# A change to a kernel

A Trainium2 kernel in Tile. Each change is traced through the code before it is run; then its result is given, and at the end why.

## The inputs

The reference program's inputs, by name, type and shape:

~~~text
x: float32 [4, 512, 256]
ctx_1024: float32 [4, 512, 256]
L0_attn_norm_w: float32 [2, 256]
L0_attn_in_proj_w: float32 [2, 1024, 256]
L0_attn_conv_w: float32 [2, 512, 4]
L0_attn_conv_b: float32 [2, 512]
L0_attn_x_proj_w: float32 [2, 48, 512]
L0_attn_dt_w: float32 [2, 512, 16]
L0_attn_dt_b: float32 [2, 512]
L0_attn_A_log: float32 [2, 512, 16]
L0_attn_Dp: float32 [2, 512]
L0_attn_out_w: float32 [2, 256, 512]
L0_xattn_Wq: float32 [256, 256]
L0_xattn_bq: float32 [256]
L0_xattn_Wk: float32 [256, 256]
L0_xattn_bk: float32 [256]
L0_xattn_Wv: float32 [256, 256]
L0_xattn_bv: float32 [256]
L0_xattn_Wo: float32 [256, 256]
L0_xattn_bo: float32 [256]
L0_ffn_Wg: float32 [256, 8]
L0_ffn_Wu: float32 [8, 256, 512]
L0_ffn_Wd: float32 [8, 512, 256]
L0_ffn_W1: float32 [256, 512]
L0_ffn_W2: float32 [512, 256]
~~~

## The kernel

This version passes the check below. Parts that the changes do not touch are left out, as marked.

~~~python
from contextlib import ExitStack
import numpy as np
import concourse.bass as bass
import concourse.tile as tile
from concourse import mybir
from concourse._compat import with_exitstack
from concourse.masks import make_identity
F32 = mybir.dt.float32
I32 = mybir.dt.int32
AF = mybir.ActivationFunctionType
ALU = mybir.AluOpType
AX = mybir.AxisListType
PSUM = bass.MemoryType.PSUM
P = 128
B, L, D = 4, 512, 256
KD = D // P
TB = L // P
NL = 2
EI = 512
NE = EI // P
NS = 16
RK = 16
DBC = RK + 2 * NS
KC = 4
PAD = KC - 1
BETA = 0.6
EPS = 1e-5
NH, HD = 16, 16
HS = 32
NG = NH * HS // P
QSCALE = 1.0 / float(np.sqrt(HD))
NX = 8
FF = 512
NF = FF // P
NTB = B * TB
TOP = 2
ROWS = B * L
NB = B * L * TOP // P + NX - 1
SPARE = NX
RW = D + 1
C_CW, C_CB, C_DTB, C_DP = 0, KC, KC + 1, KC + 2
NPC = KC + 3
NQ = 4
QP = P // NQ
SQ = NS // NQ
CHUNKS = (0, 104, 206, 308, 410, L)
NCH = len(CHUNKS) - 1
CW = CHUNKS[1]
CR = NQ + CHUNKS[2] - CHUNKS[1]
FIRST = [max(0, c - NQ) for c in CHUNKS[:-1]]
TURNS = ("ffhfh",) * 4 + ("fhfhf",) * 3 + ("hfhff",)
def blocks(ap):
    return ap.rearrange("(c p) f -> p c f", p=P)
@with_exitstack
def decoder_layer(
# ... lines 56 to 59 left out
    norm_w,
    in_wT,
    chan,
    a_log,
# ... lines 64 to 80 left out
):
    nc = tc.nc
    const = ctx.enter_context(tc.tile_pool(name="const", bufs=1))
    small = ctx.enter_context(tc.tile_pool(name="small", bufs=4))
    xs = const.tile([P, B, TB, D], F32, name="xs")
    ident = const.tile([P, P], F32, name="ident")
    make_identity(nc, ident)
    neghalf = const.tile([P, TB], F32, name="neghalf")
    nc.vector.memset(neghalf, -0.5)
    def inv_sqrt(var):
        ve = small.tile([P, TB], F32, name="ve")
        nc.vector.tensor_scalar_add(ve, var, EPS)
        rstd = small.tile([P, TB], F32, name="rstd")
        nc.gpsimd.tensor_tensor(rstd, ve, neghalf, ALU.pow)
        return rstd
    def layernorm(dst, src):
        mv = small.tile([P, TB, 2], F32, name="mv")
        for t in range(TB):
            st = small.tile([P, nc.vector.BN_STATS_DIM], F32, name="st")
            nc.vector.bn_stats(st, src[:, t, :])
            nc.vector.bn_aggr(mv[:, t, :], st)
        rstd = inv_sqrt(mv[:, :, 1])
        for t in range(TB):
            nc.vector.tensor_scalar(
                dst[:, t, :], src[:, t, :], mv[:, t, 0:1], rstd[:, t : t + 1], ALU.subtract, ALU.mult
            )
    def transposed(psum, dst, src, evacuate):
        for k in range(KD):
            pt = psum.tile([P, L], F32, tag="mm", name="pt")
            for t in range(TB):
                nc.tensor.transpose(pt[:, t * P : (t + 1) * P], src[:, t, k * P : (k + 1) * P], ident)
            evacuate(dst[:, k, :], pt, k)
    def by_halves(dst, pt, k):
        if k % 2 == 0:
            nc.scalar.copy(dst, pt)
        else:
            nc.vector.tensor_copy(dst, pt)
    kept = ctx.enter_context(tc.tile_pool(name="kept", bufs=1, space=bass.MemoryType.DRAM))
    kept_k = [kept.tile([NH * HS, L], F32, name=f"kept_k{b}") for b in range(B)]
    kept_q = [kept.tile([NH * HS, L], F32, name=f"kept_q{b}") for b in range(B)]
    kept_v = [kept.tile([L, NH * HS], F32, name=f"kept_v{b}") for b in range(B)]
    def to_heads(dst, src):
        for m in range(KD):
            n = P // HD
            rows = dst[m * n * HS : (m + 1) * n * HS, :].rearrange("(h r) t -> h r t", r=HS)
            nc.sync.dma_start(rows[:, :HD, :], src[:, m, :])
    rows_in = kept.tile([NX * ROWS + SPARE * P, RW], F32, name="rows_in")
    rows_out = kept.tile([NB * P + TOP * B * L, D], F32, name="rows_out")
    def queries(b, bank, new, wqs, bqs):
        xn = new([P, TB, D], "xn")
        mv = small.tile([P, TB, 2], F32, name="mv")
        for t in range(TB):
            st = small.tile([P, nc.vector.BN_STATS_DIM], F32, name="st")
# ... lines 134 to 136 left out
        low = small.tile([P, TB], F32, name="low")
        nc.vector.tensor_scalar_mul(low, mv[:, :, 0], -1.0)
        rstd = inv_sqrt(mv[:, :, 1])
        nc.gpsimd.tensor_tensor(low, low, rstd, ALU.mult)
        yield True
        for t in range(TB):
            nc.scalar.activation(
                xn[:, t, :], xs[:, b, t, :], AF.Identity, bias=low[:, t : t + 1], scale=rstd[:, t : t + 1]
            )
        yield True
# ... lines 147 to 155 left out
        for m in range(KD):
# ... lines 157 to 161 left out
            yield True
            nc.scalar.activation(qs[:, m, :], pq, AF.Identity, bias=bqs[:, m : m + 1], scale=QSCALE)
            yield False
        to_heads(kept_q[b], qs)
        yield False
    def chained(*steps):
        for s in steps:
            yield from s
    late = ctx.enter_context(tc.tile_pool(name="late", bufs=1))
    late2 = ctx.enter_context(tc.tile_pool(name="late2", bufs=2))
    with ExitStack() as ph:
        hold = ph.enter_context(tc.tile_pool(name="ssm_hold", bufs=1))
        wp = ph.enter_context(tc.tile_pool(name="ssm_w", bufs=1))
        wp2 = ph.enter_context(tc.tile_pool(name="ssm_w2", bufs=2))
        dram = ph.enter_context(tc.tile_pool(name="ssm_dram", bufs=2, space=bass.MemoryType.DRAM))
        pre1 = ph.enter_context(tc.tile_pool(name="ssm_pre1", bufs=1))
        pre2 = ph.enter_context(tc.tile_pool(name="ssm_pre2", bufs=2))
        ring6 = ph.enter_context(tc.tile_pool(name="ssm_ring6", bufs=6))
        pre6 = ph.enter_context(tc.tile_pool(name="ssm_pre6", bufs=6))
        ring2 = ph.enter_context(tc.tile_pool(name="ssm_ring2", bufs=2))
        ring3 = ph.enter_context(tc.tile_pool(name="ssm_ring3", bufs=3))
        ps_beta = ph.enter_context(tc.tile_pool(name="ssm_ps_beta", bufs=1, space=PSUM))
        ps_v = ph.enter_context(tc.tile_pool(name="ssm_ps_v", bufs=1, space=PSUM))
        ps_vf = ph.enter_context(tc.tile_pool(name="ssm_ps_vf", bufs=1, space=PSUM))
        ps_y = ph.enter_context(tc.tile_pool(name="ssm_ps_y", bufs=1, space=PSUM))
        ps = ph.enter_context(tc.tile_pool(name="ssm_ps", bufs=2, space=PSUM))
        ph.enter_context(tc.manual_schedule())
        joined = hold.tile([P, QP], F32, name="joined")
# ... lines 190 to 192 left out
        beta = ps_beta.tile([P, 2, L], F32, name="beta")
        nc.vector.memset(beta, BETA)
        nc.vector.memset(beta[:, :, 0:1], 0.0)
        decays = [hold.tile([P, 2, L], F32, name=f"decay{i}") for i in range(4)]
        for dA in decays:
            nc.vector.memset(dA[:, :, 0:1], 0.0)
        xpads = [hold.tile([P, PAD + L], F32, name=f"xpad{i}") for i in range(2)]
        for t in xpads:
            nc.vector.memset(t[:, 0:PAD], 0.0)
        nothing = hold.tile([P, RW], F32, name="nothing")
        nc.gpsimd.memset(nothing, 0.0)
        def emptied(r, step=8 * P):
            nc.sync.dma_start(
                rows_in[r : r + step, :].rearrange("(p j) d -> p j d", p=P),
                nothing.unsqueeze(1).to_broadcast([P, step // P, RW]),
            )
            return r + step
        power = hold.tile([P, 2, CW], F32, name="power")
        far = hold.tile([P, 2, NQ], F32, name="far")
        carried = hold.tile([P, NQ, P], F32, name="carried")
        nc.gpsimd.memset(carried, 0.0)
        firsts = hold.tile([P, NCH, NQ], F32, name="firsts")
        band = hold.tile([P, NCH, NQ, CW], F32, name="band")
        def powers():
            seed = pre1.tile([P, 2, L], F32, tag="w", name="seed")
# ... lines 218 to 221 left out
            run = pre1.tile([P, 2, L], F32, tag="ln", name="run")
# ... lines 223 to 235 left out
        one = hold.tile([P, D], F32, name="one")
        nc.gpsimd.memset(one[:1], 1.0)
        def rows_between():
            for i, tables in enumerate((kept_k, kept_q)):
                for dst in tables:
                    for c in range(0, L, D):
                        rows = dst.rearrange("(h r) t -> r h t", r=HS)[HD:, :, c : c + D]
                        if i == 0:
                            nc.sync.dma_start(rows[:1], one[:1].unsqueeze(1).to_broadcast([1, NH, D]))
                        n = HD - 1 + i
                        nc.sync.dma_start(
                            rows[1 - i :], nothing[:n, :D].unsqueeze(1).to_broadcast([n, NH, D])
                        )
                        yield
        def banded(first=False):
            for c in range(NCH):
# ... lines 252 to 261 left out
                for r in range(NQ):
                    nc.scalar.activation(
                        band[:CR, c, r, :w], power[:CR, min(c, 1), :w], AF.Copy, scale=firsts[:CR, c, r : r + 1]
                    )
                yield
        weights = {}
        def load_weights(l):
            nw = wp.tile([P, KD], F32, name="nw")
            nc.sync.dma_start(nw, norm_w[l].rearrange("(k p) -> p k", p=P), allow_slow_non_contiguous=True)
            inw = [None, None]
            inw[0] = wp.tile([P, KD, EI], F32, name="inw0")
            nc.sync.dma_start(inw[0], blocks(in_wT[l])[:, :, :EI])
            chn = wp.tile([P, NE, NPC], F32, name="chn")
            nc.sync.dma_start(chn, blocks(chan[l]))
            xpw = wp.tile([P, NE, DBC], F32, name="xpw")
            nc.sync.dma_start(xpw, blocks(xp_wT[l]))
            dtw = wp.tile([RK, EI], F32, name="dtw")
            nc.sync.dma_start(dtw, dt_wT[l])
            scaleA = wp2.tile([P, NE, NQ, SQ], F32, name="scaleA")
            nc.sync.dma_start(scaleA, a_log[l])
            nc.scalar.activation(scaleA, scaleA, AF.Exp)
            taps = wp.tile([P, NE, KC, P], F32, name="taps")
            diagD = wp2.tile([P, NE, P], F32, name="diagD")
            weights[l] = nw, inw, chn, xpw, dtw, [], scaleA, taps, diagD
        def load_others(l):
            outw = late.tile([P, NE, D], F32, name="outw")
            nc.sync.dma_start(outw, blocks(out_wT[l]))
            weights[l][5].append(outw)
            weights[l][1][1] = wp.tile([P, KD, EI], F32, name="inw1")
            nc.sync.dma_start(weights[l][1][1], blocks(in_wT[l])[:, :, EI:])
        def diagonals(l):
            chn, taps, diagD = weights[l][2], *weights[l][7:]
            def scaled(dst, column):
                if l == 0:
                    nc.gpsimd.tensor_scalar(dst, ident, column, None, ALU.mult)
                else:
                    nc.scalar.activation(dst, ident, AF.Copy, scale=column)
            for e in range(NE):
                for k in range(KC):
                    scaled(taps[:, e, k, :], chn[:, e, C_CW + k : C_CW + k + 1])
                scaled(diagD[:, e, :], chn[:, e, C_DP : C_DP + 1])
        made = {}
        stored = set()
        def bank(name):
            return ps.tile([P, L], F32, tag="mm", name=name)
        def inner(l, half, xnT, m):
            pp = bank("pp")
            for k in range(KD):
                nc.tensor.matmul(
                    pp,
                    weights[l][1][half][:, k, m * P : (m + 1) * P],
                    xnT[:, k, :],
                    start=(k == 0),
                    stop=(k == KD - 1),
                )
            return pp
        def spread(s, n):
            _, Cs, rows = made[s][3]
            Cs[n] = ring6.tile([P, L], F32, name="Cs")
            for q in range(NQ):
                r = RK + NS + q * SQ + n
                nc.sync.dma_start(Cs[n][q * QP : (q + 1) * QP], rows[r : r + 1, :].partition_broadcast(QP))
        def prologue(l, b, gated=None):
            cur = xs[:, b]
            if l == 0:
                xt = pre1.tile([P, TB, D], F32, tag="u", name="xt")
                nc.sync.dma_start(xt, blocks(x[b]))
            if b == 0:
                load_weights(l)
            nw, inw, chn, xpw, dtw, _, scaleA, taps, diagD = weights[l]
            if l == 0:
                mv = small.tile([P, TB, 2], F32, name="mv")
                for t in range(TB):
                    st = small.tile([P, nc.vector.BN_STATS_DIM], F32, name="st")
                    nc.vector.bn_stats(st, xt[:, t, :])
                    nc.vector.bn_aggr(mv[:, t, :], st)
                low = small.tile([P, TB], F32, name="low")
                nc.vector.tensor_scalar_mul(low, mv[:, :, 0], -1.0)
                rstd = inv_sqrt(mv[:, :, 1])
                rms = small.tile([P, TB], F32, name="rms")
                nc.gpsimd.tensor_tensor(rms, rstd, rstd, ALU.mult)
                nc.gpsimd.tensor_tensor(rms, rms, mv[:, :, 1], ALU.mult)
                nc.gpsimd.tensor_scalar(rms, rms, EPS, None, ALU.add)
                nc.gpsimd.tensor_tensor(rms, rms, neghalf, ALU.pow)
                nc.gpsimd.tensor_tensor(low, low, rstd, ALU.mult)
                both = small.tile([P, TB, 2], F32, name="both")
                nc.gpsimd.tensor_tensor(both[:, :, 0], rstd, rms, ALU.mult)
                nc.gpsimd.tensor_tensor(both[:, :, 1], low, rms, ALU.mult)
                yield
                if b == 0:
                    diagonals(l)
                xn = pre1.tile([P, TB, D], F32, tag="big", name="xn")
                for t in range(TB):
                    nc.scalar.activation(
                        xn[:, t, :], xt[:, t, :], AF.Identity, bias=both[:, t, 1:2], scale=both[:, t, 0:1]
                    )
                yield
            else:
                if b == 0:
                    diagonals(l)
                ssq = small.tile([P, TB], F32, name="ssq")
                xn = pre1.tile([P, TB, D], F32, tag="big", name="xn")
                for t in range(TB):
                    nc.scalar.activation(
                        xn[:, t, :], cur[:, t, :], AF.Square, scale=float(D) ** -0.5, accum_out=ssq[:, t : t + 1]
                    )
                yield
                yield
                rstd = small.tile([P, TB], F32, name="rstd")
                nc.gpsimd.tensor_scalar(rstd, ssq, EPS, None, ALU.add)
                nc.gpsimd.tensor_tensor(rstd, rstd, neghalf, ALU.pow)
                yield
                for t in range(TB):
                    nc.scalar.activation(xn[:, t, :], cur[:, t, :], AF.Copy, scale=rstd[:, t : t + 1])
                yield
                yield
            def gate(e):
                pz = inner(gated[0], 1, made[gated][4], e)
                yield
                nc.scalar.activation(gates_of(gated)[e // 2][:, e % 2, :], pz, AF.Silu)
            if gated is not None:
                yield from gate(0)
            xnT = pre2.tile([P, KD, L], F32, name="xnT")
# ... lines 385 to 389 left out
            yield
            for k in range(KD):
                nc.scalar.activation(xnT[:, k, :], pts[k], AF.Copy, scale=nw[:, k : k + 1])
            if l == 0:
                for t in range(TB):
                    nc.scalar.activation(
                        cur[:, t, :], xt[:, t, :], AF.Identity, bias=low[:, t : t + 1], scale=rstd[:, t : t + 1]
                    )
            xb = []
            for i in range(2):
                pps = []
# ... lines 401 to 405 left out
                for j in range(2):
# ... lines 407 to 415 left out
                        )
                        if k % 2 == 1:
                            yield
                    xb.append(pre6.tile([P, L], F32, name="xb"))
                    nc.scalar.activation(xb[e], pcs[j], AF.Silu, bias=chn[:, e, C_CB : C_CB + 1])
                    if gated is not None and e > 0:
                        yield from gate(e)
            pd = bank("pd")
# ... lines 424 to 428 left out
            dbc = pre1.tile([DBC, L], F32, name="dbc")
            nc.scalar.copy(dbc, pd[:DBC, :])
            rows = dram.tile([DBC, L], F32, name="rows")
            nc.sync.dma_start(rows, dbc)
            Bs = pre2.tile([P, SQ - 1, L], F32, name="Bs")
# ... lines 434 to 437 left out
            wide = dram.tile([2, EI, L], F32, name="wide")
# ... lines 439 to 443 left out
            def steps_of(i):
                for j in range(2):
                    e = 2 * i + j
                    pas[e] = bank("pa")
                    nc.tensor.matmul(pas[e], dtw[:, e * P : (e + 1) * P], dbc[:RK, :], start=True, stop=True)
# ... lines 449 to 460 left out
            for i in range(2):
                big = pre1.tile([P, 2, L], F32, name="big")
                u = pre1.tile([P, 2, L], F32, name="u")
                for j in range(2):
                    bias = chn[:, 2 * i + j, C_DTB : C_DTB + 1]
                    nc.scalar.activation(u[:, j, :], pas[2 * i + j], AF.Abs, bias=bias)
                    nc.scalar.activation(big[:, j, :], pas[2 * i + j], AF.Relu, bias=bias)
                    if j == 0:
                        yield
                nc.scalar.activation(u, u, AF.Exp, scale=-1.0)
                yield
                sums = [bank("sum") for _ in range(2)]
                def added(t, first=False, last=False):
                    for j in range(2):
                        nc.tensor.matmul(sums[j], ident, t[:, j, :], start=first, stop=last)
                if i == 0:
                    ways = carried.rearrange("p c (d q) -> p c d q", q=QP)
# ... lines 478 to 485 left out
                w = pre1.tile([P, 2, L], F32, name="w")
                nc.scalar.activation(w, u, AF.Identity, bias=1.0)
                added(big, first=True)
                added(u)
                ln = pre1.tile([P, 2, L], F32, name="ln")
                nc.scalar.activation(ln, w, AF.Ln)
                yield
                nc.scalar.activation(w, w, AF.Identity, bias=1.0, scale=-1.0)
                added(ln)
                yield
                added(w, last=True)
                yield True
                for j in range(2):
                    nc.vector.tensor_tensor(w[:, j, :], sums[j], xb[2 * i + j], ALU.mult)
                    nc.scalar.mul(ln[:, j, :], sums[j], -1.0)
                for k, t in ((1, w), (0, ln)):
                    nc.sync.dma_start(blocks(wide[k, 2 * i * P : (2 * i + 2) * P, :]), t)
                stored.update(((l, b), e, q) for e in (2 * i, 2 * i + 1) for q in (0, 2))
                yield
                dxT = pre2.tile([P, NCH, 2 * P], F32, name="dxT")
# ... lines 506 to 523 left out
                for c in range(NCH - 1):
                    k = CW if c == 0 else CR
                    nc.tensor.matmul(
                        pt[:, 2 * P :], carried[:k, c, :], dxT[:k, c, :], start=(c == 0), stop=(c == NCH - 2)
# ... lines 528 to 535 left out
        def gates_of(s):
            l, b = s
            if made[s][0] is None:
                made[s][0] = [late2.tile([P, 2, L], F32, name="z") for _ in range(2)]
            return made[s][0]
        def gates(s):
            for e in range(NE):
                pz = inner(s[0], 1, made[s][4], e)
                yield
                nc.scalar.activation(gates_of(s)[e // 2][:, e % 2, :], pz, AF.Silu)
        steps = [(l, b) for l in range(NL) for b in range(B)]
        pairs = [(s, e, q) for s in steps for e in range(NE) for q in (0, 2)]
        units = []
        for i in range(len(pairs)):
            ns, js = iter(range(1, SQ)), iter(((0,), (1,)))
            units += [(i, next(ns), (0, 1)) if c == "f" else (i, 0, next(js)) for c in TURNS[i % len(TURNS)]]
        per = len(TURNS[0])
        groups = [u for u, (i, n, js) in enumerate(units) if 0 in js]
        wholes = [u for u in groups if units[u][1] > 0]
        copies = {}
        def copied(i):
            s, e, q = pairs[i]
            wide = made[s][2]
            copies[i] = {}
            for k, name in ((1, "dxs"), (0, "deltas")):
                t = ring2.tile([P, 2, L], F32, name=name)
                src = wide[k, e * P + q * QP : e * P + (q + 2) * QP, :].rearrange("(a p) t -> p a t", a=2)
                for r in range(NQ):
                    nc.sync.dma_start(t[r * QP : (r + 1) * QP], src)
                copies[i][k] = t
        entering = {}
        decaying = {}
        def decayed(u):
            i, n, js = units[u]
            s, e, q = pairs[i]
            dA = decays[groups.index(u) % len(decays)]
            decaying[i, n] = dA
            for j in range(2):
                nc.scalar.activation(
                    dA[:, j, 1:], copies[i][0][:, j, 1:], AF.Exp, scale=weights[s[0]][6][:, e, q + j, n : n + 1]
                )
        def driven(u):
            i, n, js = units[u]
            Bs = made[pairs[i][0]][3][0]
            m = ring3.tile([P, 2, L], F32, name="m")
            nc.gpsimd.tensor_tensor(m, copies[i][1], Bs[:, n - 1, :].unsqueeze(1).to_broadcast([P, 2, L]), ALU.mult)
            entering[u] = m
        ys = {}
        projections = []
        left = []
        filtering = {}
        def filtered(u):
            i, n, (j,) = units[u]
            s, e, q = pairs[i]
            v = ps_vf.tile([P, L], F32, name="vf")
            first = e % 2 * P + (q + j) * QP
            for c in range(NCH):
                k = CW if c == 0 else CR
                for r in range(NQ):
                    nc.tensor.matmul(
                        v[r * QP : (r + 1) * QP, CHUNKS[c] : CHUNKS[c + 1]],
                        made[s][5][e // 2][:k, c, first : first + QP],
                        band[:k, c, r, : CHUNKS[c + 1] - CHUNKS[c]],
                        start=True,
                        stop=True,
                    )
            filtering[u] = v
        def scanned(u):
            i, n, js = units[u]
            dA = decaying[i, n][:, js[0] : js[-1] + 1, :]
            if n == 0:
                v = filtering.pop(u)
                h = ring3.tile([P, L], F32, name="hh")
                nc.vector.tensor_tensor_scan(h, dA[:, 0, :], v, 0.0, ALU.mult, ALU.add)
                return h.unsqueeze(1)
            v = ps_v.tile([P, 2, L], F32, name="v")
            nc.vector.tensor_tensor_scan(
                v.rearrange("p n t -> p (n t)"),
                beta.rearrange("p n t -> p (n t)"),
                entering.pop(u).rearrange("p n t -> p (n t)"),
                0.0,
                ALU.mult,
                ALU.add,
            )
            h = ring3.tile([P, 2, L], F32, name="h")
            nc.vector.tensor_tensor_scan(
                h.rearrange("p n t -> p (n t)"),
                dA.rearrange("p n t -> p (n t)"),
                v.rearrange("p n t -> p (n t)"),
                0.0,
                ALU.mult,
                ALU.add,
            )
            return h
        def weighted(u, h):
            i, n, js = units[u]
            Cs = made[pairs[i][0]][3][1]
            nc.gpsimd.tensor_tensor(h, h, Cs[n].unsqueeze(1).to_broadcast([P, len(js), L]), ALU.mult)
            return h
        def summed(u, *hcs):
            i, n, js = units[u]
            s, e, q = pairs[i]
            if (s, e) not in ys:
                ys[s, e] = ps_y.tile([P, L], F32, name="y")
                xb = made[s][1]
                nc.tensor.matmul(
                    ys[s, e], weights[s[0]][8][:, e, :], xb[e], start=True, stop=False
                )
            for j in range(2):
                nc.tensor.matmul(
                    ys[s, e][(q + j) * QP : (q + j + 1) * QP, :],
                    joined,
                    hcs[j],
                    start=False,
                    stop=(u % per == per - 1),
                )
        def finished(s, e):
            l, b = s
            z = made[s][0]
            gated = z[e // 2][:, e % 2, :]
            nc.vector.tensor_tensor(gated, ys.pop((s, e)), gated, ALU.mult)
            if e < NE - 1:
                return
            made.pop(s)
            if s == steps[-1]:
                left.extend((z, weights[l][5][0]))
            else:
                projections.append(projected(s, z))
        def projected(s, z):
            l, b = s
            outw = weights[l][5][0]
            if l == NL - 1:
                xt = pre1.tile([P, TB, D], F32, tag="w", name="xt")
                nc.sync.dma_start(xt, blocks(x[b]))
            for t in range(0, TB, 2):
                po = ps.tile([P, 2, D], F32, tag="mm", name="po")
# ... lines 672 to 680 left out
                yield
                cur = xs[:, b, t : t + 2, :]
                nc.vector.tensor_tensor(cur, cur, po, ALU.add)
                if l == NL - 1:
                    nc.gpsimd.tensor_tensor(cur, cur, xt[:, t : t + 2, :], ALU.add)
            yield
        DOUBLE = (8, 23, 38), (8, 13, 18, 23, 30, 33, 38)
        ready = set()
        AHEAD = 2
        LEAD = 3
        background = prologue(*steps[0])
        next(background)
        powers()
        load_others(0)
        while pairs[1] not in stored:
            next(background)
        copied(0)
        copied(1)
        for _ in banded(True):
            pass
        for u in wholes[:AHEAD]:
            driven(u)
        while (steps[0], 0) not in ready:
            next(background)
        for n in (0, 3):
            spread(steps[0], n)
        for u in groups[:LEAD]:
            decayed(u)
        owed = []
        pending = []
        empty = 0
        fillers = rows_between()
        def kept_from():
            wqk = wp.tile([P, KD, EI], F32, name="inw0")
            nc.sync.dma_start(wqk[:, :, :D], blocks(wqT))
            nc.sync.dma_start(wqk[:, :, D:], blocks(wkT))
            bqs = wp.tile([P, KD], F32, name="nw")
            nc.sync.dma_start(bqs, bq)
            nc.scalar.mul(bqs, bqs, QSCALE)
            bks = small.tile([P, KD], F32, name="bks")
            nc.sync.dma_start(bks, bk)
            room = wp.tile([P, NE, KC, P], F32, name="taps").rearrange("p e k q -> p (e k q)")
            wv = room[:, : KD * D].rearrange("p (k d) -> p k d", k=KD)
            nc.sync.dma_start(wv, blocks(wvT))
            vs = room[:, KD * D :].rearrange("p (i h r) -> p i h r", i=3, r=HS)
            nc.gpsimd.memset(vs, 0.0)
# ... lines 727 to 729 left out
            def context(b):
                pool, tag = ((pre1, "ln"), (pre2, "Bs"), (pre1, "ln"), (pre2, "dxT"))[b]
                cTs.append(pool.tile([P, KD, L], F32, tag=tag, name="cT"))
                nc.sync.dma_start(cTs[b], blocks(ctxT[b]))
            context(0)
            context(1)
            for b in range(B):
                cT = cTs[b]
                if b < B - 1:
                    for later in queries(
                        b, bank, lambda shape, name: pre1.tile(shape, F32, tag=where[name], name=name), wqk, bqs
                    ):
                        if later:
                            yield
                else:
                    yield
                ks = pre2.tile([P, KD, L], F32, tag="xnT", name="ks")
                for m in range(KD):
# ... lines 748 to 756 left out
                    yield
                    nc.scalar.activation(ks[:, m, :], pk, AF.Identity, bias=bks[:, m : m + 1])
                to_heads(kept_k[b], ks)
                for t in range(0, TB, 2):
                    pv = ps.tile([P, 2, D], F32, tag="mm", name="pv")
# ... lines 762 to 779 left out
        for u, (i, n, js) in enumerate(units):
            s, e, q = pairs[i]
            if u % 16 == 15 and empty < NX * ROWS + SPARE * P:
                empty = emptied(empty)
            if u % 16 == 7:
                next(fillers, None)
            if u % per == 0 and (e, q) == (0, 0):
                k = steps.index(s)
                if k == 0:
                    background = chained(background, prologue(*steps[1], s))
                    foreground = None
                else:
                    for _ in background:
                        pass
                    if s == (1, 0):
                        load_others(1)
                    if k + 1 < len(steps):
                        background, foreground = prologue(*steps[k + 1], s), None
                    else:
                        background, foreground = kept_from(), gates(s)
                slot = 0
            if u in groups and groups.index(u) + LEAD < len(groups):
                later = groups[groups.index(u) + LEAD]
                i2 = units[later][0]
                if later % per == 0 and i2 + 1 < len(pairs):
                    while pairs[i2 + 1] not in stored:
                        next(background)
                    copied(i2 + 1)
                owed.append(later)
            between = units[u - 1][1:] == (0, (0,))
            while owed and not between and (n > 0 or 0 in js):
                decayed(owed.pop())
            if n > 0 and wholes.index(u) + AHEAD < len(wholes):
                driven(wholes[wholes.index(u) + AHEAD])
            if u % per == 2 and q == 0 and u > per:
                finished(*pairs[i - 1][:2])
            h = scanned(u)
            if projections:
                if (n > 0 or 0 in js) and next(projections[0], s) is s:
                    projections.pop()
            elif slot > 1 and foreground is not None:
                if next(foreground, s) is s:
                    foreground = None
            early = n == 0 and js == (0,)
            hc = weighted(u, h)
            def filters():
                if u + 2 < len(units) and units[u + 2][1] == 0:
                    s2, e2 = pairs[units[u + 2][0]][:2]
                    while (s2, e2 // 2) not in ready:
                        next(background)
                    filtered(u + 2)
            def sums():
                while pending and slot % (2 * per) != 1:
                    summed(*pending.pop(0))
            if early:
                filters()
                sums()
                half = hc[:, 0, :]
            else:
                if n > 0:
                    filters()
                if 0 < slot <= 6 or not projections and foreground is None:
                    held = next(background, None)
                    if held is None and not projections and (
                        n > 0 and (k == 0 and slot < 20 or k == len(steps) - 1 or units[(u + 1) % len(units)][1] > 0) or slot in DOUBLE[k < len(steps) - 1]
                    ):
                        next(background, None)
                sums()
                if n == 0:
                    filters()
                pending.append((u, hc[:, 0, :], hc[:, 1, :]) if n > 0 else (u, half, hc[:, 0, :]))
            if k + 1 < len(steps) and slot in (36, 38):
                spread(steps[k + 1], 0 if slot == 36 else 3)
            if slot == 36 and k + 1 < len(steps):
                bands = banded()
            if slot >= 36 and k + 1 < len(steps):
                for _ in range(2):
                    next(bands, None)
            slot += 1
        for _ in background:
            pass
        for sum_of in pending:
            summed(*sum_of)
        finished(*pairs[-1][:2])
    route = ctx.enter_context(tc.tile_pool(name="route", bufs=1))
    route2 = ctx.enter_context(tc.tile_pool(name="route2", bufs=2))
    dram = ctx.enter_context(tc.tile_pool(name="tables", bufs=1, space=bass.MemoryType.DRAM))
    wgs = route.tile([P, KD, NX], F32, name="wgs")
    ties_to = route.tile([P, NX, NX], F32, name="ties_to")
# ... lines 869 to 878 left out
    every = route.tile([P, P], F32, name="every")
    nc.gpsimd.memset(every, 1.0)
    lower = route.tile([P, P], F32, name="lower")
# ... lines 882 to 890 left out
    region = route.tile([P, NX], F32, name="region")
    nc.gpsimd.iota(region, pattern=[[ROWS, NX]], base=1, channel_multiplier=0, allow_small_or_imprecise_dtypes=True)
    chain = route.tile([P, NX, TB], F32, name="chain")
    nc.gpsimd.memset(chain, 1.0)
    nc.gpsimd.memset(chain[:, :, 0:1], 0.0)
    full = route.tile([P, NTB], F32, name="full")
    nc.gpsimd.iota(full, pattern=[[P, NTB]], base=0, channel_multiplier=0, allow_small_or_imprecise_dtypes=True)
    nth = route.tile([P, NB], F32, name="nth")
    nc.gpsimd.iota(nth, pattern=[[1, NB]], base=0, channel_multiplier=0, allow_small_or_imprecise_dtypes=True)
    own = route.tile([P, NB], F32, name="own")
    nc.gpsimd.iota(own, pattern=[[0, NB]], base=0, channel_multiplier=1, allow_small_or_imprecise_dtypes=True)
    unread = route.tile([P, NB], F32, name="unread")
    nc.gpsimd.iota(unread, pattern=[[P, NB]], base=0, channel_multiplier=1, allow_small_or_imprecise_dtypes=True)
    result = route.tile([P, TOP, NTB], F32, name="result")
# ... lines 905 to 911 left out
    def apart(sent, others):
        for o in others:
            tc.declare_no_dep(sent, o, reason="rows of their own")
        others.append(sent)
    def behind(reader, writers):
        for w in writers:
            tc.add_manual_dep(
                reader,
                w.name,
                mybir.DependencyInfo(mybir.DependencyClass.Sync, mybir.DependencyReason.DATA),
                reason="rows of any of them",
            )
    scatters = []
    xnTs = [route.tile([P, KD, L], F32, name=f"xnT{b}") for b in range(B)]
    sel = route.tile([P, B, TB, NX], F32, name="sel")
    rank = route.tile([P, B, TB, NX], F32, name="rank")
    place = route.tile([P, B, TB, NX], F32, name="place")
    portion = route.tile([P, B, TB, 2], F32, name="portion")
    counts = [route.tile([P, NX], F32, name=f"counts{b}") for b in range(B + 1)]
    nc.vector.memset(counts[0], 0.0)
    def routed(b, bank):
        one = [P, TB, NX]
        two = [P, TB, NX, NX]
        row = [route2.tile([P, TB, RW], F32, name=f"row{c}") for c in range(TOP)]
# ... lines 936 to 938 left out
        mv = small.tile([P, TB, 2], F32, name="mv")
        for t in range(TB):
            st = small.tile([P, nc.vector.BN_STATS_DIM], F32, name="st")
            nc.vector.bn_stats(st, xs[:, b, t, :])
            nc.vector.bn_aggr(mv[:, t, :], st)
            yield False
        rstd = inv_sqrt(mv[:, :, 1])
        yield False
        for t in range(TB):
            nc.vector.tensor_scalar(
                xn[:, t, :], xs[:, b, t, :], mv[:, t, 0:1], rstd[:, t : t + 1], ALU.subtract, ALU.mult
            )
            if t % 2 == 1:
# ... lines 952 to 972 left out
        stat = small.tile([P, TB], F32, name="stat")
        prob = small.tile(one, F32, name="prob")
# ... lines 975 to 983 left out
        ahead = route2.tile(two, F32, name="ahead")
        ties = route2.tile(two, F32, name="ties")
# ... lines 986 to 1002 left out
        tot = small.tile([P, NX, TB], F32, name="tot")
        nc.vector.tensor_copy(tot, pc[:, n : 2 * n].rearrange("p (t e) -> p e t", e=NX))
        run = small.tile([P, NX, TB], F32, name="run")
# ... lines 1006 to 1026 left out
        pl = small.tile([P, 2, TB], F32, name="pl")
# ... lines 1028 to 1030 left out
        at = small.tile([P, 2, TB], I32, name="at")
# ... lines 1032 to 1043 left out
        share = small.tile(one, F32, name="share")
# ... lines 1045 to 1048 left out
        hit = small.tile(one, F32, name="hit")
        for c in range(2):
# ... lines 1051 to 1053 left out
            yield False
    def together(*steps):
        steps = list(steps)
        while steps:
            for s in list(steps):
                if next(s, steps) is steps:
                    steps.remove(s)
    att_act = ctx.enter_context(tc.tile_pool(name="att_act", bufs=2))
    att_w = ctx.enter_context(tc.tile_pool(name="att_w", bufs=1))
    wo = att_w.tile([P, KD, D], F32, name="wo")
    up = att_w.tile([P, KD, FF], F32, name="up")
    dn = att_w.tile([P, NF, D], F32, name="dn")
    bos = att_w.tile([P, D], F32, name="bos")
    def projected(b, un, bank, ts=range(TB)):
        for t in ts:
# ... lines 1069 to 1074 left out
            rec = small.tile([P, NH], F32, name="rec")
            nc.vector.reciprocal(rec, heads[:, :, HD])
            on = att_act.tile([P, NH, HD], F32, name="on")
# ... lines 1078 to 1084 left out
            oT = att_act.tile([P, KD, P], F32, name="oT")
# ... lines 1086 to 1093 left out
    with ExitStack() as ph:
        wp = ph.enter_context(tc.tile_pool(name="att_hold", bufs=1))
        ring = ph.enter_context(tc.tile_pool(name="att_ring", bufs=2))
        exps = ph.enter_context(tc.tile_pool(name="att_exp", bufs=5))
        ps = ph.enter_context(tc.tile_pool(name="att_ps", bufs=3, space=PSUM))
        ps_o = ph.enter_context(tc.tile_pool(name="att_ps_o", bufs=1, space=PSUM))
        ph.enter_context(tc.manual_schedule())
        qpads = [wp.tile([P, NG, L], F32, name=f"qpad{i}") for i in range(2)]
        kpads = [wp.tile([P, NG, L], F32, name=f"kpad{i}") for i in range(2)]
        vpads = [wp.tile([P, TB, NH, HS], F32, name=f"vpad{i}") for i in range(2)]
        def fetched(b):
            for g in range(NG):
                for dst, src in ((kpads[b % 2], kept_k[b]), (qpads[b % 2], kept_q[b])):
                    nc.sync.dma_start(dst[:, g, :], src[g * P : (g + 1) * P, :])
            nc.sync.dma_start(vpads[b % 2].rearrange("p t h d -> p t (h d)"), blocks(kept_v[b]))
        fetched(0)
        tops = []
        for i in range(2):
            t = wp.tile([P, TB, P], F32, name=f"tops{i}")
            nc.vector.memset(t, 0.0)
            tops.append(t)
        bvs = wp.tile([P, KD], F32, name="bvs")
        nc.sync.dma_start(bvs, bv)
        nc.sync.dma_start(wo, blocks(woT))
        nc.sync.dma_start(bos, bo.partition_broadcast(P))
        wqs = wp.tile([P, KD, D], F32, name="wqs")
        nc.sync.dma_start(wqs, blocks(wqT))
        bqs = wp.tile([P, KD], F32, name="bqs")
        nc.sync.dma_start(bqs, bq)
        xt = ring.tile([P, TB, D], F32, tag="wide", name="xt")
        nc.sync.dma_start(xt, blocks(x[B - 1]))
        nc.sync.dma_start(wgs, blocks(wg))
        nc.sync.dma_start(up, blocks(w1))
        nc.sync.dma_start(dn, blocks(w2))
        nc.scalar.mul(bqs, bqs, QSCALE)
        def bank(name):
            return ps_o.tile([P, L], F32, tag="mm", name=name)
        LEAD = 10
        lowered = {}
        def flipped(u):
            b, g = divmod(u, NG)
            pt = bank("pt")
            for t in range(TB):
                nc.tensor.transpose(pt[:, t * P : (t + 1) * P], tops[u % 2][:, t, :], ident)
            yield True
            q = ring.tile([P, L], F32, name="q")
            nc.vector.tensor_tensor(q, qpads[b % 2][:, g, :], pt, ALU.add)
            lowered[u] = q
            yield False
        def values(u, kb, o, at):
            b, g = divmod(u, NG)
            for j in range(4):
                nc.tensor.matmul(
                    o[j * HS : (j + 1) * HS, :],
                    vpads[b % 2][:, kb, 4 * g + j, :],
                    at[j // 2][:, j % 2, :],
                    start=(kb == 0),
                    stop=(kb == TB - 1),
                )
        def completed():
            z, outw = left
            cur = xs[:, B - 1]
            for t in range(TB):
                po = bank("po")
# ... lines 1158 to 1165 left out
                yield True
                nc.vector.tensor_tensor(cur[:, t, :], cur[:, t, :], po[:, :D], ALU.add)
                if t == TB - 1:
                    nc.gpsimd.tensor_tensor(cur, cur, xt, ALU.add)
                yield False
        def biased():
            wide = ring.tile([P, KD, P], F32, name="wide_bv")
            nc.scalar.copy(wide, bvs.unsqueeze(2).to_broadcast([P, KD, P]))
            pb = bank("pb")
            for k in range(KD):
                nc.tensor.matmul(pb[:, :D], wide[:, k, :], wo[:, k, :], start=(k == 0), stop=(k == KD - 1))
            yield True
            nc.vector.tensor_tensor(bos, bos, pb[:, :D], ALU.add)
            yield False
        held = None
        between = chained(
            completed(),
            biased(),
            queries(B - 1, bank, lambda shape, name: ring.tile(shape, F32, tag="wide", name=name), wqs, bqs),
        )
        un, outs, at = {}, {}, {}
        n = B * NG * 8
        for s in range(-LEAD, n + 2):
# ... lines 1189 to 1191 left out
            if k == 2 and g == 0 and 0 <= b < B:
                un[b] = att_act.tile([P, NG, L], F32, name="un")
                if b > 0:
                    for _ in between:
                        held = None
                    between = chained(projected(b - 1, un[b - 1], bank), routed(b - 1, bank))
            if k == 2 and g == 1 and 0 <= b:
                if b + 1 < B:
                    fetched(b + 1)
# ... lines 1201 to 1204 left out
            if here:
                for h in (1 - hp,) if ahead else (1, 0)[: 2 - 2 * hp]:
                    sT = ps.tile([P, 2, L], F32, tag="pair", name="sT")
# ... lines 1208 to 1211 left out
            if ahead:
# ... lines 1213 to 1215 left out
                for h in (hp,) if here else (0, 1)[: 2 - 2 * hp]:
                    sc = ps.tile([P, 2, L], F32, tag="pair", name="sc")
# ... lines 1218 to 1223 left out
            for o, l, m in mms:
                nc.tensor.matmul(o, l, m, start=True, stop=True)
            if held is not None:
                next(held, None)
                held = None
# ... lines 1229 to 1233 left out
            for h, sT in sTs:
                a = exps.tile([P, 2, L], F32, name="at")
# ... lines 1236 to 1242 left out
            if k % 2 == 1:
                u3, k3 = divmod(s - 3, 8)
                if u3 >= 0:
                    if k3 == 0:
                        outs[u3] = ps_o.tile([P, L], F32, tag="o", name="o")
# ... lines 1248 to 1253 left out
    with ExitStack() as ph:
        hold = ph.enter_context(tc.tile_pool(name="ffn_hold", bufs=1))
        act2 = ph.enter_context(tc.tile_pool(name="ffn_act2", bufs=2))
        act6 = ph.enter_context(tc.tile_pool(name="ffn_act6", bufs=6))
        ps = ph.enter_context(tc.tile_pool(name="ffn_ps", bufs=2, space=PSUM))
        ph.enter_context(tc.manual_schedule())
        wus = hold.tile([P, KD, NX * FF], F32, name="wus")
        wds = hold.tile([P, NF, NX * D], F32, name="wds")
# ... lines 1262 to 1264 left out
        def shared(b):
            hT = act2.tile([P, NF, L], F32, name="hT")
            for f in range(NF):
                pu = ps.tile([P, L], F32, tag="up", name="pu")
# ... lines 1269 to 1278 left out
            for t in range(TB):
                pw = ps.tile([P, L], F32, tag="down", name="pw")
# ... lines 1281 to 1291 left out
        def placed():
            wide = [P, NX, NTB]
            begun = hold.tile(wide, F32, name="begun")
# ... lines 1295 to 1297 left out
            nblk = hold.tile([P, NX], F32, name="nblk")
            nc.vector.tensor_reduce(nblk, begun, AX.X, ALU.add)
            last = hold.tile([P, NX], F32, name="last")
            nc.vector.tensor_tensor_scan(last, every[:, :NX], nblk, 0.0, ALU.mult, ALU.add)
            past = hold.tile([P, NB, NX], F32, name="past")
# ... lines 1303 to 1308 left out
            whose = hold.tile([P, NB], F32, name="whose")
            nc.vector.tensor_reduce(whose, past, AX.X, ALU.add)
            which = hold.tile([1, NB], I32, name="which")
            nc.vector.tensor_scalar(which, whose[0:1], float(NX - 1), None, ALU.min)
            nc.vector.tensor_tensor(past, past, nblk.unsqueeze(1).to_broadcast([P, NB, NX]), ALU.mult)
            done = hold.tile([P, NB], F32, name="done")
# ... lines 1315 to 1317 left out
            source = hold.tile([P, NB], I32, name="source")
# ... lines 1319 to 1321 left out
        def bank(name):
            return ps.tile([P, L], F32, tag=next(turns), name=name)
# ... lines 1324 to 1332 left out
        def fetch(i):
            got[i] = act6.tile([P, RW], F32, name="xg")
            came = nc.gpsimd.indirect_dma_start(
                got[i],
                None,
                rows_in,
                bass.IndirectOffsetOnAxis(source[:, i : i + 1], 0),
                bounds_check=NX * ROWS + SPARE * P - 1,
            )
            if i == 0:
                behind(came.ins, scatters)
        def turn(i):
            xg = got.pop(i)
            pt = ps.tile([P, L], F32, tag="turn", name="pt")
            for k in range(KD):
                nc.tensor.transpose(pt[:, k * P : (k + 1) * P], xg[:, k * P : (k + 1) * P], ident)
            targets[i] = act6.tile([P, 1], I32, name="target")
            nc.vector.tensor_tensor(targets[i], xg[:, D : D + 1], unread[:, i : i + 1], ALU.max)
            turned[i] = act2.tile([P, D], F32, name="xgT")
            nc.vector.tensor_copy(turned[i], pt[:, :D])
        def rise(i):
            experts[i] = nc.tensor.value_load(which[0:1, i : i + 1], min_val=0, max_val=NX - 1)
            xgT = turned.pop(i)
            pu = ps.tile([P, L], F32, tag="up", name="pu")
# ... lines 1357 to 1364 left out
            risen[i] = act2.tile([P, FF], F32, name="h")
            nc.scalar.activation(risen[i], pu, AF.Gelu)
        def flip(i):
            h = risen.pop(i)
            pf = ps.tile([P, L], F32, tag="flip", name="pf")
            for f in range(NF):
                nc.tensor.transpose(pf[:, f * P : (f + 1) * P], h[:, f * P : (f + 1) * P], ident)
            flipped[i] = act2.tile([P, FF], F32, name="hgT")
            nc.vector.tensor_copy(flipped[i], pf)
        def fall(i):
            hgT = flipped.pop(i)
            e = experts.pop(i)
            pw = ps.tile([P, L], F32, tag="down", name="pw")
# ... lines 1378 to 1385 left out
            yg = act2.tile([P, D], F32, name="yg")
# ... lines 1387 to 1416 left out
        def combined(b):
            for c in range(TOP):
                for t in range(TB):
                    xt = xs[:, b, t, :]
                    nc.vector.scalar_tensor_tensor(
                        xt, came[b, c][:, t, :], portion[:, b, t, c : c + 1], xt, ALU.mult, ALU.add
                    )
                    yield
        def sent(b, ts=TB):
            for t in range(0, TB, ts):
                nc.sync.dma_start(blocks(out[b])[:, t : t + ts, :], xs[:, b, t : t + ts, :])
# ... lines 1428 to 1477 left out
def kernel(**inputs):
# ... lines 1479 to 1482 left out
    for name, a in _arranged({k: np.asarray(v) for k, v in inputs.items()}).items():
        a = np.ascontiguousarray(a)
        arrays[f"in_{name}_dram"] = a
        args.append(nc.dram_tensor(f"in_{name}_dram", a.shape, mybir.dt.from_np(a.dtype), kind="ExternalInput").ap())
    args.append(nc.dram_tensor("out_0_dram", (B, L, D), F32, kind="ExternalOutput").ap())
# ... lines 1488 to 1492 left out
~~~

## The check

Each version is built for the chip and then run in the instruction-level simulator with its race detector on. The run must end, and the outputs must be finite and agree with the reference within bounds. A version can fail by a data race, a semaphore race, a deadlock, NaN or inf, wrong values, a read of memory that it has not written, or a refusal by the build. The simulator fills memory that was never written with NaN and refuses most reads of bytes that still belong to an earlier tile. Tile gives a tile its slot at its first write; tiles of one tag take their slots in the order in which the code first writes them, while other ready work may be reordered; a deadlock over slots is found when the kernel is built.

## Change 1, to the kernel above

~~~diff
--- before.py
+++ after.py
@@ -284,11 +284,14 @@
             diagD = wp2.tile([P, NE, P], F32, name="diagD")
             weights[l] = nw, inw, chn, xpw, dtw, [], scaleA, taps, diagD
         def load_others(l):
+            weights[l][1][1] = wp.tile([P, KD, EI], F32, name="inw1")
+            nc.sync.dma_start(weights[l][1][1], blocks(in_wT[l])[:, :, EI:])
+            if l == 0:
+                load_last(l)
+        def load_last(l):
             outw = late.tile([P, NE, D], F32, name="outw")
             nc.sync.dma_start(outw, blocks(out_wT[l]))
             weights[l][5].append(outw)
-            weights[l][1][1] = wp.tile([P, KD, EI], F32, name="inw1")
-            nc.sync.dma_start(weights[l][1][1], blocks(in_wT[l])[:, :, EI:])
         def diagonals(l):
             chn, taps, diagD = weights[l][2], *weights[l][7:]
             def scaled(dst, column):
@@ -326,6 +329,8 @@
             if l == 0:
                 xt = pre1.tile([P, TB, D], F32, tag="u", name="xt")
                 nc.sync.dma_start(xt, blocks(x[b]))
+                if b > 0:
+                    yield
             if b == 0:
                 load_weights(l)
             nw, inw, chn, xpw, dtw, _, scaleA, taps, diagD = weights[l]
@@ -390,11 +395,6 @@
             yield
             for k in range(KD):
                 nc.scalar.activation(xnT[:, k, :], pts[k], AF.Copy, scale=nw[:, k : k + 1])
-            if l == 0:
-                for t in range(TB):
-                    nc.scalar.activation(
-                        cur[:, t, :], xt[:, t, :], AF.Identity, bias=low[:, t : t + 1], scale=rstd[:, t : t + 1]
-                    )
             xb = []
             for i in range(2):
                 pps = []
@@ -416,6 +416,15 @@
                         )
                         if k % 2 == 1:
                             yield
+                        if l == e == 0 and k == 1:
+                            for t in range(TB):
+                                nc.scalar.activation(
+                                    cur[:, t, :],
+                                    xt[:, t, :],
+                                    AF.Identity,
+                                    bias=low[:, t : t + 1],
+                                    scale=rstd[:, t : t + 1],
+                                )
                     xb.append(pre6.tile([P, L], F32, name="xb"))
                     nc.scalar.activation(xb[e], pcs[j], AF.Silu, bias=chn[:, e, C_CB : C_CB + 1])
                     if gated is not None and e > 0:
@@ -683,7 +692,6 @@
                 nc.vector.tensor_tensor(cur, cur, po, ALU.add)
                 if l == NL - 1:
                     nc.gpsimd.tensor_tensor(cur, cur, xt[:, t : t + 2, :], ALU.add)
-            yield
         DOUBLE = (8, 23, 38), (8, 13, 18, 23, 30, 33, 38)
         ready = set()
         AHEAD = 2
@@ -797,7 +805,11 @@
                         background, foreground = prologue(*steps[k + 1], s), None
                     else:
                         background, foreground = kept_from(), gates(s)
+                if k > 0 and k + 1 < len(steps) and steps[k + 1][0] == 0:
+                    next(background)
                 slot = 0
+            if s == (1, 0) and slot == 10:
+                load_last(1)
             if u in groups and groups.index(u) + LEAD < len(groups):
                 later = groups[groups.index(u) + LEAD]
                 i2 = units[later][0]
@@ -811,11 +823,12 @@
                 decayed(owed.pop())
             if n > 0 and wholes.index(u) + AHEAD < len(wholes):
                 driven(wholes[wholes.index(u) + AHEAD])
-            if u % per == 2 and q == 0 and u > per:
+            gating = 3 if TURNS[i // 2 * 2 % len(TURNS)][1] == "h" else 2
+            if u % per == gating and q == 0 and u > per:
                 finished(*pairs[i - 1][:2])
             h = scanned(u)
             if projections:
-                if (n > 0 or 0 in js) and next(projections[0], s) is s:
+                if n > 0 and next(projections[0], s) is s:
                     projections.pop()
             elif slot > 1 and foreground is not None:
                 if next(foreground, s) is s:
@@ -829,7 +842,7 @@
                         next(background)
                     filtered(u + 2)
             def sums():
-                while pending and slot % (2 * per) != 1:
+                while pending and not 0 < slot % (2 * per) < gating:
                     summed(*pending.pop(0))
             if early:
                 filters()
@@ -838,15 +851,15 @@
             else:
                 if n > 0:
                     filters()
-                if 0 < slot <= 6 or not projections and foreground is None:
+                if 0 < slot <= 4 or not projections and foreground is None:
                     held = next(background, None)
                     if held is None and not projections and (
                         n > 0 and (k == 0 and slot < 20 or k == len(steps) - 1 or units[(u + 1) % len(units)][1] > 0) or slot in DOUBLE[k < len(steps) - 1]
                     ):
                         next(background, None)
-                sums()
                 if n == 0:
                     filters()
+                sums()
                 pending.append((u, hc[:, 0, :], hc[:, 1, :]) if n > 0 else (u, half, hc[:, 0, :]))
             if k + 1 < len(steps) and slot in (36, 38):
                 spread(steps[k + 1], 0 if slot == 36 else 3)
~~~

### Trace

1. The hunks, in order.
 - `load_others` keeps inw1 (pool `wp`). The outw load (pool `late`, bufs=1) moves to `load_last`.
 - `prologue` with l == 0 and b > 0 gets a yield after the xt load (`pre1`, tag "u").
 - The four writes of `cur` from xt, low and rstd move from after xnT into the conv loop (e == 0, k == 1).
 - `projected` loses its last yield.
 - A `next(background)` is added at the start of steps whose successor is in layer 0 (k = 1, 2), and `load_last(1)` at slot 10 of (1,0).
 - `finished` moves to `gating` (2 or 3), and `sums` is blocked for the slots between 0 and `gating` (`ps_y`, bufs=1).
 - `projections` advance only when n > 0.
 - Forced background turns end at slot 4 instead of 6.
 - In the n == 0, j = 1 case `filters()` comes before `sums()`.

2. outw. Layer 0's outw is read by `projected` of (0,3), which runs in step (1,0). The new load is issued at slot 10. The projection needs three `next` calls at n > 0 slots. Slots 0 to 6 are f f h f h f f, and it is appended at slot 2, so the calls fall at 3, 5 and 6. The old outw is fully read before slot 10. `weights[1][5][0]` is first read by the projection of (1,0), in step (1,1). Closed. inw1 of layer 1 is still loaded at slot 0, after the drain `for _ in background`.

3. Moved `cur` writes. xt has tag "u"; the next "u" tile is `u` in the later `for i in range(2)` loop, after the conv loop. low and rstd have four slots, and a layer-0 prologue allocates one of each. `xs[:, b]` is next touched by `projected` of that step, after its prologue is drained at the next slot 0. This closes on order.

4. gating. `TURNS[i // 2 * 2 % 8][1]` is "f" for i%8 = 0..3 and "h" for 4..7. Thus e = 0 and 1 use 2, while e = 2 and 3 use 3.
 - Middle trip, e = 2: slot 20 (f) flushes unit 19 into the old y and appends 20. Slots 21 and 22 are blocked; 22 is appended. Slot 23 runs `finished` for e = 1, then `sums` writes the new y with units 20 and 22.
 - Does the h ring (bufs=3) hold? The f units are 16, 18, 20, 22, 24. Unit 22 takes 16's slot, and unit 24 takes 18's, summed by slot 20. For hh, 23 takes 17's slot, summed at slot 20.
 - The old y is read before the new one is written. `stop` still falls on u%5 == 4.

5. filters before sums at n == 0. `filtered(u + 2)` reuses `ps_vf` after `scanned(u)`, which is already issued. With h at 33 and 35, `filtered(35)` follows `scanned(33)`. No ring is crossed by the swap.

6. Projection timing against the gate, k = 1, s = (0,1), background = `prologue((0,2), s)`. First the background turns:
 - Slot 0: the explicit `next` loads xt and stops at the new yield. The else branch then runs `next`, since `not projections and foreground is None` holds: statistics, yield. held is None, n = 1 and `units[u+1][1]` = 2 > 0, so a second `next` runs: xn, yield.
 - Slot 1 (f): one `next`. `gate(0)` issues `pz = inner(...)` and yields. There is no double, as the next unit has n = 0 and slot 1 is not in DOUBLE.
 - Slot 2 (h, js = (0,)) is early: no background.
 - Slot 3 (f): one `next`. It issues the Silu into `gates_of(gated)[0]`, then goes through the left-out lines that fill `pts`, up to the yield before `xnT[:, k, :]` is copied from `pts[k]`.

7. Now the projection of (0,0). `finished` appends it at slot 2.
 - Before: `n > 0 or 0 in js` gave `next` at slot 2 (po for t = 0) and at slot 3 (add, po for t = 2). Both precede the background turn of slot 3.
 - After: slot 2 has n = 0 and is skipped. Slot 3 gives po for t = 0. Slot 4 has n = 0. Slot 5 gives the add and po for t = 2.
 So the Silu of slot 3 is now issued before the matmuls of tokens 256 to 511, which come at slot 5.

8. Does that matter for z? `late2` has bufs=2, and each step makes two "z" tiles. Those of (0,0) fill both slots, so z[0] of (0,1) takes the slot of z[0] of (0,0) at its first write, the Silu. The old z is handed to `projected(s, z)`. The matmul lines are left out, but each pass makes one `[P, 2, D]` po for two token blocks, and the gated z tiles are what it is given to project. z[0] holds channels 0 to 255 of all tokens, so the pass t = 2 reads it too. The Silu must wait for the po matmuls of slot 5.

9. A wait on a later instruction of another engine is harmless unless it closes a circle. The outw load in the passing code waited on later PE reads in this way. Tag "mm" of `ps` has bufs=2. The first writes that matter here now run: pz (slot 1), po t=0 (slot 3), pts[0], pts[1] (slot 3, background), po t=2 (slot 5).
 - pts[0] takes pz's slot and waits for the Silu, pz's only reader.
 - The Silu waits for z[0]'s old slot, that is, for the po t=2 matmuls.
 - Those matmuls stand behind the pts writes on PE. The PSUM page of the Trainium skill says PE's matmuls start and complete in program order, and the phase is under `manual_schedule`, so the order stays as written.
 - pts[1] also takes the slot of po t=0, whose reader, the vector add, is issued at slot 5.
 The circle is closed: pts[0] → Silu → po t=2 → pts[0].

10. Could the pts transposes come after that yield? The next printed line after it reads `pts[k]`, so they are written before it. Even the tag order puts pts ahead of po t=2. The circle stands.

11. Layer 1 prologues (k = 3 to 6). Five yields precede `inner`: two turns in slot 0, then slots 1, 3 and 4. `inner` comes at slot 6 and the Silu later, after po t=2 at slot 5. No circle there. k = 2 repeats k = 1. At k = 0 no projection exists, so the added yield only delays.

12. Last trips. At k = 7, `gates` starts once the projection ends at slot 6, and z[0] for e = 0 is written at slot 8, before `finished` at slot 12. `kept_from` is partly left out and is not guessed at.

13. Weighing: the moved cur writes, outw and y gating hold. The projection moved from slots 2 and 3 to slots 3 and 5, while the gate's Silu stayed at slot 3 for k = 1. With two z slots and two "mm" slots, that makes a wait circle fixed by program order, on every schedule. The forecast is a deadlock over slots, most likely found by the build.

Verdict before the run: it deadlocks (chance of passing: 8 in 100).

### Result

The version deadlocked.

~~~text
DeadlockException: Deadlock detected!
Tile z_1719 (needed by I-1721, InstActivation from kernel.py::386) is waiting for a slot of tag 'z' (without tag= or offset=, a tile's tag is its name) of pool 'late2' (bufs=2); all of that tag's slots are held by z_769, z_770.
Tile pt_1728 (needed by I-1729, InstMatmult from kernel.py::394) is waiting for a slot of tag 'mm' of pool 'ssm_ps' (bufs=2); all of that tag's slots are held by pp_1667, pt_1723.
Tile deltas_1792 (needed by I-1793, InstDMACopy from kernel.py::573) is waiting for a slot of tag 'deltas' (without tag= or offset=, a tile's tag is its name) of pool 'ssm_ring2' (bufs=2); all of that tag's slots are held by deltas_1455, deltas_1653.
If the tiles on a line above must be live at the same time, raise bufs= for their tag or give some of them another tag.
  line 1501, in kernel: with tile.TileContext(nc) as tc:
~~~

## Trying a fix

Steps 7 to 9 found this fault: `z_1719` is the Silu's tile, `pp_1667` its `pz`, and `pt_1728` is `pts[1]`, the transposes swapping slots against step 9. The set-off line is `if n > 0 and next(projections[0], s) is s:`; `projected` must read the old z before slot 3's Silu.

~~~diff
--- before.py
+++ after.py
@@ -829,5 +829,5 @@
             h = scanned(u)
             if projections:
-                if n > 0 and next(projections[0], s) is s:
+                if (n > 0 or 0 in js) and next(projections[0], s) is s:
                     projections.pop()
             elif slot > 1 and foreground is not None:
~~~

The projection's passes fall at slots 2 and 3, ahead of the background turn of slot 3, so the Silu waits only on matmuls issued before it. With the last yield gone the projection ends at slot 5, which gives the background a double turn there. By the printed yields `xb[3]` still comes at slot 13, after slot 12 has read the old `xb[1]`. The left-out parts of `kept_from` remain the main risk. Chance of passing: 82 in 100.

The patched version passed the check.

The run confirms that the circle is gone; the patched version was not run on a chip. The patch cures the fault. It gives up one part of the change, the projection advancing only at `n > 0`. The other hunks passed together, and none was tested alone. The count for `xb[3]` passes over left-out lines of the conv loop, so slot 13 is not shown.

## Why change 1 failed

The rule is in the message: a tile waits until a slot of its tag is released. Under `manual_schedule` PE keeps program order, so a tile's first write may wait for old readers only if nothing in front of those readers waits for that write. The passing kernel was protected by `n > 0 or 0 in js`, which put both `po` passes ahead of the background turn that holds the Silu. The `deltas` line is likely downstream.

On a chip. The build stops while the instructions are being ordered, so no program exists and nothing reaches a chip.

The trace in hindsight. Steps 6 to 9 decided it: the Silu at slot 3 and the second `po` at slot 5, with two slots each for "z" and "mm".

Step 9 is false in two places. It says "pts[0] takes pz's slot", but `pt_1723` holds a slot beside `pp_1667`, so the tile waiting for the Silu is pts[1]. It says "pts[1] also takes the slot of po t=0"; that slot most likely went to pts[0], since the vector add waits for nothing behind the `pts`. The circle is therefore pts[1] → Silu → po t=2 → pts[1].

Steps 8 and 10 leaned on unprinted `projected` and `pts` lines; the message supports both. Step 12 left `kept_from` open; the patched version passed, and no second fault was named.

To carry over. When a change moves the last reads of a tile to later turns of an interleaved generator, recount the turn at which the tile that needs its slot is first written, and follow every wait between the two, through one engine's order or through a shared tag such as "mm".
